# Per-step choice of which state indices send the third sequence's accumulation to ScalarE and GpSimd, with the semaphore counts rebuilt as prefix sums

A Trainium2 kernel in raw Bass, reviewed for correctness before it was run.

## The reference

~~~python
import numpy as np
import jax
import jax.numpy as jnp
def _softmax(x, axis=-1):
    return jax.nn.softmax(x, axis=axis)
def _gelu(x):
    return jax.nn.gelu(x, approximate=True)
def _silu(x):
    return jax.nn.silu(x)
def _sigmoid(x):
    return jax.nn.sigmoid(x)
def _layernorm(x, axis=-1, eps=1e-05):
    m = jnp.mean(x, axis=axis, keepdims=True)
    v = jnp.var(x, axis=axis, keepdims=True)
    return (x - m) / jnp.sqrt(v + eps)
def _scatter_add(tgt, idx, src, axis=0):
    return tgt.at[idx].add(src)
def _segment_sum(src, seg, n):
    return jax.ops.segment_sum(src, seg, n)
kernel_name = 'mk_decoder_postln_d1_seqx_r4_422b66'
def setup_inputs(seed: int=0):
    np.random.seed(seed)
    _w = jnp.asarray
    def _rec_inputs():
        import jax
        import jax.numpy as jnp
        _rk = jax.random.key(seed)
        x = -0.0003929 + 0.9999 * jax.random.normal(jax.random.fold_in(_rk, 1), (16, 128, 1024), jnp.float32)
        _lenS = 128 - jax.random.randint(jax.random.fold_in(_rk, 7), (16,), 0, max(1, 128 // 4) + 1, jnp.int32)
        _lenS2 = 128 - jax.random.randint(jax.random.fold_in(_rk, 8), (16,), 0, max(1, 128 // 4) + 1, jnp.int32)
        _ctx_4096P = jax.random.normal(jax.random.fold_in(_rk, 11), (16, 16, 1024), jnp.float32)
        _ctx_4096c = jax.random.dirichlet(jax.random.fold_in(_rk, 511), 0.3 * jnp.ones((16,), jnp.float32), (16, 128))
        _ctx_4096t = jnp.einsum('bsk,bkd->bsd', _ctx_4096c, _ctx_4096P)
        _ctx_4096t = _ctx_4096t * jax.lax.rsqrt(jnp.mean(jnp.square(_ctx_4096t)) + 1e-12) * 0.953939
        ctx_4096 = 2.81802e-05 + 1.00001 * (_ctx_4096t + 0.3 * jax.random.normal(jax.random.fold_in(_rk, 611), (16, 128, 1024), jnp.float32))
        return (x, ctx_4096)
    x, ctx_4096 = _rec_inputs()
    def _L0_attn_setup():
        import jax, jax.numpy as jnp
        import numpy as np
        H = 1024
        D_IN = 2048
        N = 16
        K = 4
        R = 64
        EPS = 1e-06
        def rms_forward(x, eps=EPS):
            xf = x.astype(jnp.float32)
            var = jnp.mean(xf * xf, axis=-1, keepdims=True)
            return (xf * jax.lax.rsqrt(var + eps)).astype(x.dtype)
        key = jax.random.key(seed)
        ks = jax.random.split(key, 10)
        s = 0.02
        hidden_states = jax.random.normal(ks[0], (2, 256, H), dtype=jnp.float32)
        W_in = jax.random.normal(ks[1], (2 * D_IN, H), dtype=jnp.float32) * s
        conv_w = jax.random.normal(ks[2], (D_IN, K), dtype=jnp.float32) * 0.2
        conv_b = jax.random.normal(ks[3], (D_IN,), dtype=jnp.float32) * 0.02
        W_x = jax.random.normal(ks[4], (R + 2 * N, D_IN), dtype=jnp.float32) * s
        W_dt = jax.random.normal(ks[5], (D_IN, R), dtype=jnp.float32) * s
        b_dt = jax.random.normal(ks[6], (D_IN,), dtype=jnp.float32) * 0.02
        A_log = jnp.log(jnp.broadcast_to(jnp.arange(1, N + 1, dtype=jnp.float32)[None, :], (D_IN, N)))
        D = jnp.ones((D_IN,), dtype=jnp.float32)
        W_out = jax.random.normal(ks[7], (H, D_IN), dtype=jnp.float32) * s
        return {'hidden_states': hidden_states, 'W_in': W_in, 'conv_w': conv_w, 'conv_b': conv_b, 'W_x': W_x, 'W_dt': W_dt, 'b_dt': b_dt, 'A_log': A_log, 'D': D, 'W_out': W_out}
    _L0_attn_all = _L0_attn_setup()
    _L0_attn_in = {k: v for k, v in _L0_attn_all.items() if k in ('W_in', 'conv_w', 'conv_b', 'W_x', 'W_dt', 'b_dt', 'A_log', 'D', 'W_out')}
    del _L0_attn_all
    def _L0_xattn_setup():
        import jax, jax.numpy as jnp
        import numpy as np
        DIM = 128
        HEADS = 8
        DIM_HEAD = 64
        HIDDEN = HEADS * DIM_HEAD
        SCALE = DIM_HEAD ** (-0.5)
        key = jax.random.key(seed)
        ks = jax.random.split(key, 9)
        b, n = (8, 1024)
        std = 1.0 / np.sqrt(DIM)
        return {'q': jax.random.normal(ks[0], (b, DIM, n), jnp.float32), 'k': jax.random.normal(ks[1], (b, DIM, n), jnp.float32), 'v': jax.random.normal(ks[2], (b, DIM, n), jnp.float32), 'Wq': jax.random.normal(ks[3], (HIDDEN, DIM), jnp.float32) * std, 'Wk': jax.random.normal(ks[4], (HIDDEN, DIM), jnp.float32) * std, 'Wv': jax.random.normal(ks[5], (HIDDEN, DIM), jnp.float32) * std, 'Wo': jax.random.normal(ks[6], (DIM, HIDDEN), jnp.float32) * (1.0 / np.sqrt(HIDDEN)), 'bo': jax.random.normal(ks[7], (DIM,), jnp.float32) * 0.01, 'g': jnp.ones((1, DIM, 1), jnp.float32)}
    _L0_xattn_all = _L0_xattn_setup()
    _L0_xattn_in = {k: v for k, v in _L0_xattn_all.items() if k in ('Wq', 'Wk', 'Wv', 'Wo', 'bo', 'g')}
    del _L0_xattn_all
    def _L0_ffn_setup():
        import jax, jax.numpy as jnp
        import numpy as np
        LORA_SCALE = 16.0 / jnp.sqrt(16.0)
        TOP_K = 2
        key = jax.random.key(seed)
        k1, k2, k3, k4 = jax.random.split(key, 4)
        B_, S, D, O, E, R = (4, 512, 1024, 1024, 4, 16)
        x = jax.random.normal(k1, (B_, S, D), dtype=jnp.float32)
        router_w = jax.random.normal(k2, (E, D), dtype=jnp.float32) * 0.02
        A = jax.random.normal(k3, (E, R, D), dtype=jnp.float32) * 0.02
        B = jax.random.normal(k4, (O,), dtype=jnp.float32)
        B = jax.random.normal(k4, (E, O, R), dtype=jnp.float32) * 0.02
        return {'x': x, 'router_w': router_w, 'A': A, 'B': B}
    _L0_ffn_all = _L0_ffn_setup()
    _L0_ffn_in = {k: v for k, v in _L0_ffn_all.items() if k in ('router_w', 'A', 'B')}
    del _L0_ffn_all
    return {'x': x, 'ctx_4096': ctx_4096, 'L0_attn_W_in': _L0_attn_in['W_in'], 'L0_attn_conv_w': _L0_attn_in['conv_w'], 'L0_attn_conv_b': _L0_attn_in['conv_b'], 'L0_attn_W_x': _L0_attn_in['W_x'], 'L0_attn_W_dt': _L0_attn_in['W_dt'], 'L0_attn_b_dt': _L0_attn_in['b_dt'], 'L0_attn_A_log': _L0_attn_in['A_log'], 'L0_attn_D': _L0_attn_in['D'], 'L0_attn_W_out': _L0_attn_in['W_out'], 'L0_xattn_Wq': _L0_xattn_in['Wq'], 'L0_xattn_Wk': _L0_xattn_in['Wk'], 'L0_xattn_Wv': _L0_xattn_in['Wv'], 'L0_xattn_Wo': _L0_xattn_in['Wo'], 'L0_xattn_bo': _L0_xattn_in['bo'], 'L0_xattn_g': _L0_xattn_in['g'], 'L0_ffn_router_w': _L0_ffn_in['router_w'], 'L0_ffn_A': _L0_ffn_in['A'], 'L0_ffn_B': _L0_ffn_in['B']}
def reference(x, ctx_4096, L0_attn_W_in, L0_attn_conv_w, L0_attn_conv_b, L0_attn_W_x, L0_attn_W_dt, L0_attn_b_dt, L0_attn_A_log, L0_attn_D, L0_attn_W_out, L0_xattn_Wq, L0_xattn_Wk, L0_xattn_Wv, L0_xattn_Wo, L0_xattn_bo, L0_xattn_g, L0_ffn_router_w, L0_ffn_A, L0_ffn_B):
    import jax
    import jax.numpy as jnp
    def _L0_attn_ref(hidden_states, W_in, conv_w, conv_b, W_x, W_dt, b_dt, A_log, D, W_out):
        import jax, jax.numpy as jnp
        import numpy as np
        H = 1024
        D_IN = 2048
        N = 16
        K = 4
        R = 64
        EPS = 1e-06
        def rms_forward(x, eps=EPS):
            xf = x.astype(jnp.float32)
            var = jnp.mean(xf * xf, axis=-1, keepdims=True)
            return (xf * jax.lax.rsqrt(var + eps)).astype(x.dtype)
        b, L, _ = hidden_states.shape
        proj = hidden_states @ W_in.T
        x, gate = (proj[..., :D_IN], proj[..., D_IN:])
        xpad = jnp.pad(x, ((0, 0), (K - 1, 0), (0, 0)))
        xc = conv_b
        for j in range(K):
            xc = xc + conv_w[:, j] * xpad[:, j:j + L, :]
        x = jax.nn.silu(xc)
        ssm = x @ W_x.T
        ts, Bm, Cm = (ssm[..., :R], ssm[..., R:R + N], ssm[..., R + N:])
        ts = rms_forward(ts)
        Bm = rms_forward(Bm)
        Cm = rms_forward(Cm)
        dt = jax.nn.softplus(ts @ W_dt.T + b_dt)
        A = -jnp.exp(A_log.astype(jnp.float32))
        def step(state, inp):
            dt_t, B_t, C_t, u_t = inp
            dA = jnp.exp(dt_t[..., None] * A)
            state = state * dA + (dt_t * u_t)[..., None] * B_t[:, None, :]
            y = jnp.einsum('bdn,bn->bd', state, C_t)
            return (state, y)
        init = jnp.zeros((b, D_IN, N), dtype=jnp.float32)
        xs = (dt.transpose(1, 0, 2), Bm.transpose(1, 0, 2), Cm.transpose(1, 0, 2), x.transpose(1, 0, 2))
        _, ys = jax.lax.scan(step, init, xs)
        y = ys.transpose(1, 0, 2) + x * D
        y = y * jax.nn.silu(gate)
        return y @ W_out.T
    def _L0_xattn_ref(q, k, v, Wq, Wk, Wv, Wo, bo, g):
        import jax, jax.numpy as jnp
        import numpy as np
        DIM = 128
        HEADS = 8
        DIM_HEAD = 64
        HIDDEN = HEADS * DIM_HEAD
        SCALE = DIM_HEAD ** (-0.5)
        b = q.shape[0]
        qh = jnp.einsum('bcn,oc->bon', q, Wq).reshape(b, HEADS, DIM_HEAD, -1)
        kh = jnp.einsum('bcn,oc->bon', k, Wk).reshape(b, HEADS, DIM_HEAD, -1)
        vh = jnp.einsum('bcn,oc->bon', v, Wv).reshape(b, HEADS, DIM_HEAD, -1)
        qh = jax.nn.softmax(qh, axis=-2) * SCALE
        kh = jax.nn.softmax(kh, axis=-1)
        context = jnp.einsum('bhdn,bhen->bhde', kh, vh)
        out = jnp.einsum('bhde,bhdn->bhen', context, qh)
        out = out.reshape(b, HIDDEN, -1)
        out = jnp.einsum('bcn,oc->bon', out, Wo) + bo[None, :, None]
        norm = jnp.maximum(jnp.sqrt(jnp.sum(out * out, axis=1, keepdims=True)), 1e-12)
        return out / norm * g * np.sqrt(DIM)
    def _L0_ffn_ref(x, router_w, A, B):
        import jax, jax.numpy as jnp
        import numpy as np
        LORA_SCALE = 16.0 / jnp.sqrt(16.0)
        TOP_K = 2
        D = x.shape[-1]
        flat = x.reshape(-1, D)
        logits = flat @ router_w.T
        topk_vals, topk_idx = jax.lax.top_k(logits, TOP_K)
        sparse = jnp.full_like(logits, -jnp.inf)
        rows = jnp.arange(logits.shape[0])[:, None]
        sparse = sparse.at[rows, topk_idx].set(topk_vals)
        gates = jax.nn.softmax(sparse, axis=-1)
        mid = jnp.einsum('tf,erf->ter', flat, A)
        all_deltas = jnp.einsum('ter,eor->teo', mid, B) * LORA_SCALE
        delta = jnp.einsum('te,teo->to', gates, all_deltas)
        return delta.reshape(*x.shape[:-1], -1)
    x = _layernorm(x + _L0_attn_ref(x, L0_attn_W_in, L0_attn_conv_w, L0_attn_conv_b, L0_attn_W_x, L0_attn_W_dt, L0_attn_b_dt, L0_attn_A_log, L0_attn_D, L0_attn_W_out), axis=-1)
    x = _layernorm(x + _L0_xattn_ref(x, ctx_4096, ctx_4096, L0_xattn_Wq, L0_xattn_Wk, L0_xattn_Wv, L0_xattn_Wo, L0_xattn_bo, L0_xattn_g), axis=-1)
    x = _layernorm(x + _L0_ffn_ref(x, L0_ffn_router_w, L0_ffn_A, L0_ffn_B), axis=-1)
    return x
_drawn_inputs = setup_inputs
def setup_inputs(seed=0):
    import zlib
    import numpy as np
    out = dict(_drawn_inputs(seed))
    spreads = {'L0_attn_D': (1.0, 0.6), 'L0_xattn_g': (1.0, 0.2)}
    factors = {'L0_attn_conv_b': 2.869, 'L0_attn_W_dt': 2.726, 'L0_attn_b_dt': 21.689}
    for name, (base, spread) in spreads.items():
        noise = np.random.default_rng([zlib.crc32(name.encode()), seed]).standard_normal(out[name].shape)
        drawn = base * np.exp(spread * noise) if base else spread * noise
        out[name] = jnp.asarray(drawn.astype(out[name].dtype))
    for name, factor in factors.items():
        out[name] = (out[name] * factor).astype(out[name].dtype)
    return out
~~~

## The kernel before

This version passed the check below.

Parts that the change does not touch are left out, as marked.

~~~python
from contextlib import ExitStack
import numpy as np
import concourse.bass as bass
from concourse import mybir
ALU = mybir.AluOpType
ACT = mybir.ActivationFunctionType
F32 = mybir.dt.float32
AX_X = mybir.AxisListType.X
LN_EXP_SET = "natural_log_exp_and_others"
P = 128
BATCH, SEQ, H = 16, 128, 1024
TOK = BATCH * SEQ
D_IN, N, R = 2048, 16, 64
DT = D_IN // P
KC = H // P
GB = 4
GT = GB * SEQ
NG = TOK // GT
QD = 4
NQ = DT // QD
NS = NG * NQ
TT = TOK // P
SS = R + 2 * N
HEADS, DH = 8, 64
HID = HEADS * DH
OT = HID // P
NT = H // P
NE, ER = 4, 16
RA = NE + NE * ER
SLOTS = NT + 3
KEY_SLOTS = (3, 5, 7, 9)
HALF = 512
LN_EPS, RMS_EPS = 1e-5, 1e-6
GATE_STEPS = 12
PROJ = ((0, R), (R, R + N), (R + N, SS))
OWN = GB - 1
ONE = 1
SPLIT = OWN - 1
SHARED = (0, 3, 6, 9, 12)
KEPT = OWN * N - len(SHARED)
LEAD = 5 * QD
ORDER = ["Z0 X0 Z1 D0 X1 D1 Z2 D2 O0 O1 O2 O3 D3 X2 Z3 X3 O4 O5 O6 O7".split()] * (NQ - 1) + \
    ["Z0 X0 O0 O1 O2 O3 D0 Z1 D1 X1 D2 Z2 D3 X2 Z3 X3 O4 O5 O6 O7".split()]
STEPS = {"Z": KC, "X": KC, "O": QD, "D": 1}
EVEN = [(6, 3), (2, 2), (2, 3), (3, 4), (2, 3), (4, 4), (2, 3), (3, 4), (3, 3), (3, 3), (3, 3), (3, 4), (2, 3), (2, 3),
        (4, 4), (3, 4)]
LATE = [(6, 3), (2, 2), (3, 3), (3, 4), (3, 3), (3, 3), (2, 3), (2, 3), (4, 4), (2, 3), (3, 3), (3, 4), (2, 3), (3, 3),
        (4, 4), (3, 4)]
SIZES = [sum(EVEN, ())] * (NQ - 1) + [sum(LATE, ())]
SPACE = 100
FREED = {"X": "conv_done", "Z": "z_exp", "O": "r_added", "D": "dt_ok", "Y": "fin"}
def has_x(s):
    return 0 <= s and LEAD + QD * s < NG * DT
def job(s, name):
    kind, i = name[0], int(name[1])
    if kind == "X":
        return ("X", LEAD + QD * s + i) if has_x(s) else None
    if kind == "O":
        return ("O", 2 * QD * (s - 1) + i) if s > 0 else None
    if kind == "D":
        return ("D", QD * (s + 1) + i) if s + 1 < NS else None
    return kind, QD * s + i
def kept(s, n, b):
    return KEPT * s + OWN * n - sum(v < n for v in SHARED) + b + 1 - (b == SPLIT and n in SHARED)
def shared(s, n):
    return len(SHARED) * s + sum(v <= n for v in SHARED)
def jobs():
    found = [("X", m) for m in range(LEAD)] + [("D", i) for i in range(QD)]
    for s in range(NS):
        found += [j for j in (job(s, name) for name in ORDER[s % NQ]) if j]
        found += [("Y", QD * s + i) for i in range(QD)]
    return found + [("O", 2 * QD * (NS - 1) + c) for c in range(2 * QD)]
JOBS = jobs()
PLACE = {j: k for k, j in enumerate(JOBS)}
TILES = [j for j in JOBS if j[0] in "XZ"]
TILE = {j: w for w, j in enumerate(TILES)}
SEMS = """const_loaded taps_loaded pool_const zeroed rows_set a_exp a_neg da_zero
xz_loaded0 xz_loaded1 xx_loaded0 xx_loaded1 w_loaded0 w_loaded1 w_loaded2 w_loaded3 w_half
x_mm conv_base conv_tap conv_done sx_exp sx_ln sx_ok u_ok u_stored0 u_stored1 u_stored2
ss_mm ss_added ss_square ss_sum ss_mean ss_ln ss_rstd ss_normed bt_mm bt_rows b_stored
wdt_loaded wo_loaded u_loaded0 u_loaded1 r_loaded brep_loaded0 brep_loaded1 brep_loaded2
dt_mm dt_abs dt_exp dt_ln dt_ok dtu_ok cg_ok exp_ok bm_ok scan_ok t_done acc_ok part_ok sum_ok part2_ok sum2_ok yt_mm fin1 fin
z_mm z_copied z_exp z_ln z_sig z_ok o_mm r_added ln_stats ln_aggr ln_eps ln_rstd ln_shift ln_ok x1_stored
p2_const ones_set ph_mm ph_ok gs_ok cn_loaded ct_loaded x1_loaded xres_loaded out_stored
k_mm k_max k_neg k_exp et_mm et_ok g_mm g_ok rk1 rk2 mt_mm mt_ok
q_mm q_max q_sub q_exp q_sum q_rec q_norm qt_mm qs_ok out_mm sq_ok
ssq_mm ssq_ln rnorm_ok y2a y2_ok l2_stats l2_aggr l2_eps l2_rstd x2_ok x2t_mm x2t_ok
ra_mm gate_step lg_neg gate_exp mg_ok mgt_mm mgt_ok delta_mm x3_add x3_ok""".split()
def program(nc, a, out):
    u_d = nc.dram_tensor("u_scratch", (DT, P, TOK), F32, kind="Internal").ap()
    b_d = nc.dram_tensor("b_scratch", (N, TOK), F32, kind="Internal").ap()
    x1_d = nc.dram_tensor("x1_scratch", (BATCH, P, H), F32, kind="Internal").ap()
    with ExitStack() as ctx:
        def sb(name, shape):
            return ctx.enter_context(nc.sbuf_tensor(name, shape, F32))
        S = {name: ctx.enter_context(nc.semaphore(name)) for name in SEMS}
# ... lines 97 to 100 left out
        def at(off, *dims):
            v = arena[:, off:off + int(np.prod(dims))]
            if len(dims) == 1:
                return v
            names = "abcd"[:len(dims)]
            return v.rearrange("p (%s) -> p %s" % (" ".join(names), " ".join(names)),
                               **dict(zip(names[1:], dims[1:])))
        brep = [at(1024 * i, 2, GT) for i in range(3)]
# ... lines 109 to 178 left out
        banks = [ctx.enter_context(nc.psum_tensor(f"banks{i}", [P, 2 * HALF], F32)) for i in range(4)]
        def bank(i):
            return banks[i // 2][:, (i % 2) * HALF:(i % 2 + 1) * HALF]
        def home(kind, i):
            return bank(4 + PLACE[kind, i] % 4)
        def by_seq(ap):
            return ap.rearrange("p (b t) -> p b t", b=GB)
        def of_tok(g):
            return slice(g * GT, (g + 1) * GT)
        consts0 = [(wxT, "WxT"), (a_sb[:, :, :], "A_log"), (dsk[:, :], "D")]
        consts2 = [(wq, "WqT"), (wk, "WkT"), (wvh[0:DH], "Wvh"), (woh[0:DH], "Woh"), (rat, "RAT"),
                   (bful[0:NE * ER, :], "Bf"), (bov[:, 0:1], "bo"), (bov[:, 1:2], "g")]
        C0, C2 = 16 * len(consts0), 16 * len(consts2)
        def sync_weights(sp, kind, i, h):
            w = TILE[kind, i]
            if w >= 2 and h == 0:
                sp.wait_ge(S["w_half"], w - 1)
            elif w >= 2:
                before, last = TILES[w - 2]
                sp.wait_ge(S["x_mm" if before == "X" else "z_mm"], last + 1)
            dst = wr[w % 2][:, 4 * h:4 * h + 4, :].rearrange("p k m -> p (k m)")
            if kind == "X":
                src = a["WinX"][i % DT][:, HALF * h:HALF * (h + 1)]
            else:
                src = a["WinZ"][i % DT][:, 4 * h:4 * h + 4, :].rearrange("p k m -> p (k m)")
            sp.dma_start(dst, src).then_inc(S[f"w_loaded{2 * (w % 2) + h}"], 16)
        def sync_ahead(sp, kind, i, h):
            w = TILE[kind, i] + 2
            if w < len(TILES):
                sync_weights(sp, *TILES[w], h)
        def sync_xz(sp, g, h):
# ... lines 210 to 236 left out
        def sync_b(sp, s, j):
            if s == NS:
                return
            g = s // NQ
            after(sp, "bm_ok", N * s + 2 * j + 2 - 6)
# ... lines 242 to 245 left out
        def sync_wo(sp, s, h):
            if s == 0:
                return
            after(sp, "o_mm", 8 * (s - 1) + 4 * h)
            dst = wo
# ... lines 251 to 266 left out
        def sync_step(sp, s):
            g, q = divmod(s, NQ)
            more, mine = s + 1 < NS, has_x(s)
            Z = [QD * s + i for i in range(QD)]
            X = [LEAD + QD * s + i for i in range(QD)]
# ... lines 272 to 277 left out
            sync_ahead(sp, "Z", Z[0], 1)
            if has_x(s - 1) or s == 0:
                sync_store_u(sp, LEAD + QD * s - 1)
            if mine:
# ... lines 282 to 285 left out
            if q < NQ - 1:
# ... lines 287 to 302 left out
                sync_wo(sp, s, 1)
            else:
                if more:
                    sync_rows(sp, g + 1)
# ... lines 307 to 347 left out
        def sync_seq(sp, b, store=None, context=True):
# ... lines 349 to 352 left out
            sp.dma_start(cT, a["ctxT"][bass.ds(b, 1)].rearrange("a p n c -> (a p) n c"))\
                .then_inc(S["ct_loaded"], 16)
            if store is not None:
                sync_store(sp, store)
            if context:
# ... lines 358 to 365 left out
        def pe_tile(pe, kind, i, k):
            w = TILE[kind, i]
            g = i // DT
            early = kind == "X" and g == 0
            x, name = (xz, "xz_loaded") if kind == "Z" or early else (xx, "xx_loaded")
            if k == 0:
                pe_room(pe, kind, i)
            if k % 4 == 0:
                pe.wait_ge(S[f"w_loaded{2 * (w % 2) + k // 4}"], 16 * (w // 2 + 1))
                pe.wait_ge(S[f"{name}{k // 4}"], 16 * (g if name == "xx_loaded" else g + 1))
            last = nc.tensor.matmul(home(kind, i), wr[w % 2][:, k, :], x[:, k, :], start=(k == 0),
                                    stop=(k == KC - 1))
            if k == 3:
                last.then_inc(S["w_half"], 1)
            if k == KC - 1:
                last.then_inc(S["x_mm" if kind == "X" else "z_mm"], 1)
        def pe_dt(pe, i):
            s = i // QD
# ... lines 384 to 388 left out
        def pe_out(pe, i, k):
            s, c = divmod(i, 8)
            h, b = divmod(c, GB)
            if k == 0:
                pe_room(pe, "O", i)
                pe.wait_ge(S["fin"], QD * (s + 1))
                pe.wait_ge(S["wo_loaded"], 16 * (2 * s + h + 1))
            w = wo_end if s == NS - 1 and h == 1 else wo
            last = nc.tensor.matmul(home("O", i), yq[:, k, b * P:(b + 1) * P], w[:, k, :],
                                    start=(k == 0), stop=(k == QD - 1))
# ... lines 399 to 415 left out
        def pe_filler(pe, s, p):
            sizes = SIZES[s % NQ]
            lo, hi = sum(sizes[:p]), sum(sizes[:p + 1])
            start = 0
            for name in ORDER[s % NQ]:
                found = job(s, name)
                for k in range(STEPS[name[0]]):
                    if lo <= start + k < hi and found:
                        kind, i = found
                        if kind == "D":
                            pe_dt(pe, i)
                        elif kind == "O":
                            pe_out(pe, i, k)
                        else:
                            pe_tile(pe, kind, i, k)
                start += STEPS[name[0]]
            assert start == SPACE
        def pe_step(pe, s):
            g, q = divmod(s, NQ)
            for n in range(N):
                U = N * s + n
                def turn(b):
                    if b == 1:
                        after(pe, "part_ok", U)
                    elif b > 1:
                        pe.wait_ge(S["acc_ok"], kept(s, n, b - 2))
                    elif U and (n - 1) % N in SHARED:
                        pe.wait_ge(S["part2_ok"], shared((U - 1) // N, (U - 1) % N))
                    elif U:
                        pe.wait_ge(S["acc_ok"], kept((U - 1) // N, (U - 1) % N, SPLIT))
                    for i in range(QD):
                        last = nc.tensor.transpose(bank(2 + b % 2)[:, i * P:(i + 1) * P],
                                                   hb[n % 4][:, i * GT + b * P:i * GT + (b + 1) * P],
                                                   ident[:, :])
                    last.then_inc(S["t_done"], 1)
                pe.wait_ge(S["scan_ok"], QD * (U + 1))
                if n == 2 and (has_x(s - 1) or s == 0):
                    pe.wait_ge(S["ss_added"], (LEAD + QD * s) // 2)
                if n == 5 and q == NQ - 1 and s + 1 < NS:
                    pe.wait_ge(S["bt_rows"], g + 2)
                if n == 12 and has_x(s):
                    pe.wait_ge(S["ss_added"], (LEAD + QD * s) // 2 + 1)
                turn(0)
                turn(1)
                pe_filler(pe, s, 2 * n)
                turn(2)
                turn(3)
                if n == 1 and (has_x(s - 1) or s == 0):
                    pe.wait_ge(S["acc_ok"], kept(s, n, SPLIT))
                    pe_ssm(pe, (LEAD + QD * s) // 2 - 1)
                if n == 4 and q == NQ - 1 and s + 1 < NS:
                    pe.wait_ge(S["acc_ok"], kept(s, n, SPLIT))
                    pe_rows(pe, g + 1)
                if n == 11 and has_x(s):
                    pe.wait_ge(S["acc_ok"], kept(s, n, SPLIT))
                    pe_ssm(pe, (LEAD + QD * s) // 2)
                pe_filler(pe, s, 2 * n + 1)
            pe.wait_ge(S["acc_ok"], KEPT * (s + 1))
            pe.wait_ge(S["sum_ok"], (N - 1) * (s + 1))
            pe.wait_ge(S["sum2_ok"], (len(SHARED) - 1) * (s + 1))
            for i in range(QD):
                pe_room(pe, "Y", QD * s + i)
                y = home("Y", QD * s + i)
                for b in (0, 1, OWN):
                    nc.tensor.transpose(y[:, b * P:(b + 1) * P], acc[:, b, i * P:(i + 1) * P], ident[:, :])
                nc.tensor.matmul(y[:, SPLIT * P:OWN * P], acc[:, SPLIT, i * P:(i + 1) * P], ident[:, :],
                                 start=True, stop=False)
                last = nc.tensor.matmul(y[:, SPLIT * P:OWN * P], acc2[:, i * P:(i + 1) * P], ident[:, :],
                                        start=False, stop=True)
                last.then_inc(S["yt_mm"], 1)
        def pe_keys(pe, b, o):
            if o == 0:
                pe.wait_ge(S["cn_loaded"], 16 * b + 16)
            else:
                pe.wait_ge(S["k_exp"], 4 * b + o)
            for h in range(2):
                last = nc.tensor.matmul(bank(2 + h), wk[:, o * P:(o + 1) * P],
                                        cn[:, h * HALF:(h + 1) * HALF], start=True, stop=True)
            last.then_inc(S["k_mm"], 1)
        def pe_keys_turn(pe, b, t):
            if t == 0:
                pe.wait_ge(S["k_exp"], 4 * b + 4)
                pe.wait_ge(S["qs_ok"], 8 * b)
            elif t == 1:
                pe.wait_ge(S["mt_ok"], b)
            else:
                pe.wait_ge(S["et_ok"], 8 * b + t - 1)
            dst = bank(4 + 2 * (t % 2))
# ... lines 504 to 529 left out
        def pe_query_turn(pe, b, r):
            pe.wait_ge(S["q_norm"], 8 * b + r + 1)
            if r == 0:
                pe.wait_ge(S["et_ok"], 8 * b + 7)
            else:
                pe.wait_ge(S["qs_ok"], 8 * b + r)
            for o in range(OT):
# ... lines 537 to 539 left out
        def pe_sequence(pe, b, keys, tail):
            for t in range(SLOTS):
                if t < NT:
                    pe_query(pe, b, t)
                if keys and t in KEY_SLOTS:
                    pe_keys(pe, b + 1, KEY_SLOTS.index(t))
                if t < 4:
                    pe_keys_turn(pe, b, 2 * t)
# ... lines 548 to 593 left out
        PE_TAIL = {
# ... lines 595 to 599 left out
        PE_TAIL_LATE = {5: pe_x2_turn, 6: pe_router, 8: pe_gated}
# ... lines 601 to 652 left out
            act.wait_ge(S["ss_rstd"], g + 1)
            for b in range(GB):
                nc.scalar.activation(ssn[:, b, lo:hi], ssacc[:, b, lo:hi], ACT.Copy, scale=ss3[:, j, b:b + 1])\
                    .then_inc(S["ss_normed"], 1)
        def act_ss(act, g):
            act.wait_ge(S["ss_mean"], 2 * (g + 1))
            nc.scalar.activation(ss3[:, :, :], ss3[:, :, :], ACT.Ln).then_inc(S["ss_ln"], 1)
            act.wait_ge(S["ss_ln"], g + 1)
            nc.scalar.activation(ss3[:, :, :], ss3[:, :, :], ACT.Exp, scale=-0.5).then_inc(S["ss_rstd"], 1)
        def act_ln_apply(act, g, t):
            act.wait_ge(S["ln_shift"], g + 1)
            nc.scalar.activation(rbuf[:, t, :], rbuf[:, t, :], ACT.Identity, bias=nm1[:, t:t + 1],
                                 scale=ve1[:, t:t + 1]).then_inc(S["ln_ok"], 1)
        def act_part(act, s, n):
            act.wait_ge(S["t_done"], QD * (N * s + n + 1))
            if n == 0:
                after(act, "yt_mm", QD * s)
                act.wait_ge(S["cg_ok"], s // NQ + 1)
                dst = acc[:, OWN, :]
            else:
                after(act, "sum_ok", (N - 1) * s + max(n - 2, 0))
                dst = part[:, n % 2, :]
            nc.scalar.activation(dst, bank(3), ACT.Identity, scale=cg[:, OWN, n:n + 1])\
                .then_inc(S["part_ok"], 1)
        def act_part2(act, s, n):
            k = SHARED.index(n)
            act.wait_ge(S["t_done"], QD * (N * s + n) + SPLIT + 1)
            if k == 0:
                after(act, "yt_mm", QD * s)
                act.wait_ge(S["cg_ok"], s // NQ + 1)
                dst = acc2
            else:
                after(act, "sum2_ok", (len(SHARED) - 1) * s + k - 2)
                dst = part2[:, k % 2, :]
            nc.scalar.activation(dst, bank(2), ACT.Identity, scale=cg[:, SPLIT, n:n + 1])\
                .then_inc(S["part2_ok"], 1)
        def act_between(act, s, n, slot):
            g, q = divmod(s, NQ)
            more, mine, mined = s + 1 < NS, has_x(s), has_x(s - 1)
            Z, D = QD * s, QD * (s + 1)
            X = LEAD + QD * s
            e = 4 * n + slot
            if mined and e == 1:
                act_base(act, X - 1)
            if (mined or s == 0) and e == 5:
                act_x_exp(act, X - 1)
                act_x_ln(act, X - 1)
            if (mined or s == 0) and e == 6:
                act_x_sig(act, X - 1)
            if e == 16:
                act_z_copy(act, Z)
            if e == 17:
                if q == NQ - 1 and more:
                    act_ss_square(act, g + 1)
                act_z_exp(act, Z)
                act_z_ln(act, Z)
            if e == 18:
                act_z_sig(act, Z)
            if mine and e == 20:
                act_base(act, X)
            if q == 1 and g > 0 and e in (21, 22, 23, 27):
                act_ln_apply(act, g - 1, (21, 22, 23, 27).index(e))
            if mine and e == 28:
                act_x_exp(act, X)
# ... lines 717 to 720 left out
            if q < NQ - 1:
# ... lines 722 to 760 left out
                if e == 49:
                    act_dt_exp(act, D + 3)
                    act_dt_ln(act, D + 3)
            else:
                if more and e == 21:
                    act_ss(act, g + 1)
# ... lines 767 to 815 left out
            if mine and e == 57:
                act_x_exp(act, X + 2)
                act_x_ln(act, X + 2)
            if mine and e == 58:
                act_x_sig(act, X + 2)
            if e == 60:
                act_z_copy(act, Z + 3)
            if e == 61:
                act_z_exp(act, Z + 3)
                act_z_ln(act, Z + 3)
            if e == 62:
                act_z_sig(act, Z + 3)
        def act_step(act, s):
            q = s % NQ
            for n in range(N):
                U = N * s + n
                for i in range(QD):
                    if n == 0:
                        act.wait_ge(S["dt_ok"], QD * s + i + 1)
                    after(act, "scan_ok", QD * U + i - 1)
                    nc.scalar.activation(by_seq(bank(i % 2))[:, :, 1:SEQ],
                                         by_seq(dt[s % 2][:, i, :])[:, :, 1:SEQ], ACT.Exp,
                                         scale=a_sb[:, QD * q + i, n:n + 1]).then_inc(S["exp_ok"], 1)
                    act_between(act, s, n, i)
                if U >= 2:
                    if (U - 2) % N in SHARED:
                        act_part2(act, (U - 2) // N, (U - 2) % N)
                    act_part(act, (U - 2) // N, (U - 2) % N)
        def act_keys(act, b, o):
            act.wait_ge(S["k_neg"], 4 * b + o + 1)
            if o == 0:
                act.wait_ge(S["et_mm"], 8 * b)
                act.wait_ge(S["rk1"], b)
            nc.scalar.activation(ek[:, o, :], banks[1][:, :], ACT.Exp, bias=nkm[:, o:o + 1],
                                 accum_out=ksum[:, o:o + 1]).then_inc(S["k_exp"], 1)
        def act_sequence(act, b, keys, tail):
            for t in range(SLOTS):
                if t < 4:
                    for r in (2 * t, 2 * t + 1):
                        act.wait_ge(S["et_mm"], 8 * b + r + 1)
                        if r == 0:
                            act.wait_ge(S["g_mm"], b)
                        nc.scalar.activation(ekT[:, r, :], bank(4 + 2 * (r % 2)), ACT.Copy)\
                            .then_inc(S["et_ok"], 1)
                if keys and t - 1 in KEY_SLOTS:
                    act_keys(act, b + 1, KEY_SLOTS.index(t - 1))
                if t < NT:
                    act.wait_ge(S["q_sub"], 8 * b + t + 1)
                    nc.scalar.activation(qe[:, t, :], qe[:, t, :], ACT.Exp).then_inc(S["q_exp"], 1)
                if tail and t in ACT_TAIL:
                    ACT_TAIL[t](act, b - 1)
# ... lines 867 to 905 left out
                    .then_inc(S["x2t_ok"], 1)
        def act_gate(act, b):
            act.wait_ge(S["lg_neg"], b + 1)
            nc.scalar.activation(lex[:, :], lg[:, :], ACT.Exp, bias=nlm[:, :]).then_inc(S["gate_exp"], 1)
        def act_gated_turned(act, b):
            act.wait_ge(S["mgt_mm"], b + 1)
            nc.scalar.activation(mgT, bank(7)[:, 0:P], ACT.Copy).then_inc(S["mgt_ok"], 1)
        ACT_TAIL = {
            0: lambda act, b: act_attended(act, b, 0),
            1: lambda act, b: act_attended(act, b, 1),
            2: act_norm,
            7: act_gate,
        }
        ACT_TAIL_LATE = {5: act_x2_turned, 8: act_gated_turned}
        def pool_rstd(pool, g):
            pool.wait_ge(S["ln_eps"], g + 1)
            nc.gpsimd.tensor_tensor(ve1[:, :], ve1[:, :], mhalf[:, 0:GB], ALU.pow).then_inc(S["ln_rstd"], 1)
        def pool_sums(pool, s, n):
            if n == 0:
                return
            pool.wait_ge(S["part_ok"], N * s + n + 1)
            after(pool, "sum_ok", (N - 1) * s + n - 1)
            v = acc[:, OWN, :]
            nc.gpsimd.tensor_tensor(v, v, part[:, n % 2, :], ALU.add).then_inc(S["sum_ok"], 1)
        def pool_sums2(pool, s, n):
            k = SHARED.index(n)
            if k == 0:
                return
            pool.wait_ge(S["part2_ok"], shared(s, n))
            after(pool, "sum2_ok", (len(SHARED) - 1) * s + k - 1)
            nc.gpsimd.tensor_tensor(acc2, acc2, part2[:, k % 2, :], ALU.add).then_inc(S["sum2_ok"], 1)
        def pool_u(pool, m):
            pool.wait_ge(S["sx_ok"], m + 1)
            nc.gpsimd.tensor_tensor(cv[m % 3], cv[m % 3], sgx, ALU.mult).then_inc(S["u_ok"], 1)
        def pool_z(pool, j):
            v = zs[:, j % QD, :]
            pool.wait_ge(S["z_sig"], j + 1)
            nc.gpsimd.tensor_tensor(v, v, sgz, ALU.mult).then_inc(S["z_ok"], 1)
        def pool_step(pool, s):
            g, q = divmod(s, NQ)
            mine, mined = has_x(s), has_x(s - 1)
            Z, X = QD * s, LEAD + QD * s
            pool.wait_ge(S["dt_ok"], QD * (s + 1))
            pool.wait_ge(S[f"u_loaded{s % 2}"], 16 * (s // 2 + 1))
            after(pool, "bm_ok", N * s)
            nc.gpsimd.tensor_tensor(dtu, dt[s % 2], uq[s % 2], ALU.mult).then_inc(S["dtu_ok"], 1)
            pool.wait_ge(S["dtu_ok"], s + 1)
            for n in range(N):
                U = N * s + n
                if U >= 4:
                    pool_sums(pool, (U - 4) // N, (U - 4) % N)
                    if (U - 4) % N in SHARED:
                        pool_sums2(pool, (U - 4) // N, (U - 4) % N)
                if n == 1 and s > 0:
                    pool_z(pool, Z - 1)
                if n == 1 and mined:
                    pool_u(pool, X - 2)
                if n == 3 and (mined or s == 0):
                    pool_u(pool, X - 1)
                if n == 6:
                    pool_z(pool, Z)
                if n == (8 if q < NQ - 1 else 11):
                    pool_z(pool, Z + 1)
                if n == 10 and mine:
                    pool_u(pool, X)
                if n == (12 if q < NQ - 1 else 14):
                    pool_z(pool, Z + 2)
                if n == 13 and mine:
                    pool_u(pool, X + 1)
                pair = U // 2
                if n % 2 == 0:
                    pool.wait_ge(S[f"brep_loaded{pair % 3}"], 16 * (pair // 3 + 1))
                after(pool, "t_done", QD * (U - 3))
                nc.gpsimd.tensor_tensor(
                    hb[n % 4].rearrange("p (i t) -> p i t", i=QD), dtu,
                    brep[pair % 3][:, n % 2:n % 2 + 1, :].broadcast_to([P, QD, GT]), ALU.mult)\
                    .then_inc(S["bm_ok"], 1)
# ... lines 983 to 998 left out
        def dve_taps(dve, m):
            dve.wait_ge(S["conv_base"], m + 1)
            c = by_seq(cv[m % 3])
            for sh in range(1, 4):
                if sh > 1:
                    dve.wait_ge(S["conv_tap"], 2 * m + sh - 1)
                last = nc.vector.scalar_tensor_tensor(
                    c[:, :, sh:SEQ], by_seq(home("X", m))[:, :, 0:SEQ - sh], taps[:, m % DT, 3 - sh:4 - sh],
                    c[:, :, sh:SEQ], ALU.mult, ALU.add)
                last.then_inc(S["conv_tap" if sh < 3 else "conv_done"], 1)
        def dve_ss_add(dve, p):
            v = ssacc.rearrange("p b s -> p (b s)")
            dve.wait_ge(S["ss_mm"], p + 1)
            if p % (DT // 2) == 0:
                last = nc.vector.tensor_copy(v, bank(2)[:, 0:GB * SS])
            else:
                dve.wait_ge(S["ss_added"], p)
                last = nc.vector.tensor_tensor(v, v, bank(2)[:, 0:GB * SS], ALU.add)
# ... lines 1017 to 1029 left out
            after(dve, "dt_mm", DT * g)
            after(dve, "b_stored", 16 * g)
            nc.vector.tensor_copy(tsb[0:SS, :], bank(2)[0:SS, :]).then_inc(S["bt_rows"], 1)
        def dve_dt(dve, j):
            d = dt[j // QD % 2][:, j % QD, :]
            dve.wait_ge(S["dt_ln"], j + 1)
            nc.vector.scalar_tensor_tensor(d, home("D", j), 0.0, d, ALU.max, ALU.add)\
                .then_inc(S["dt_ok"], 1)
        def dve_scan(dve, U, i):
            if i == 0:
                dve.wait_ge(S["bm_ok"], U + 1)
            dve.wait_ge(S["exp_ok"], QD * U + i + 1)
            h = hb[U % 4][:, i * GT:(i + 1) * GT]
            nc.vector.tensor_tensor_scan(h, bank(i % 2), h, 0.0, ALU.mult, ALU.add)\
                .then_inc(S["scan_ok"], 1)
        def dve_acc(dve, s, n, b):
            fresh = n == (1 if b == SPLIT else 0)
            dve.wait_ge(S["t_done"], QD * (N * s + n) + b + 1)
            c = cg[:, b, n:n + 1]
            if n == 0 and b == 0:
                after(dve, "yt_mm", QD * s)
                dve.wait_ge(S["cg_ok"], s // NQ + 1)
            if fresh:
                last = nc.vector.tensor_scalar(acc[:, b, :], bank(2 + b % 2), c, None, ALU.mult)
            else:
                before = n - 2 if b == SPLIT and n - 1 in SHARED else n - 1
                dve.wait_ge(S["acc_ok"], kept(s, before, b))
                last = nc.vector.scalar_tensor_tensor(acc[:, b, :], bank(2 + b % 2), c, acc[:, b, :],
                                                      ALU.mult, ALU.add)
            last.then_inc(S["acc_ok"], 1)
        def dve_out(dve, s, c):
            i = 8 * (s - 1) + c
            h, b = divmod(c, GB)
            v = rbuf[:, b, h * HALF:(h + 1) * HALF]
            if c == 0 and (s - 1) % NQ == 0:
                dve.wait_ge(S["r_loaded"], 16 * ((s - 1) // NQ + 1))
            dve.wait_ge(S["o_mm"], i + 1)
            after(dve, "r_added", 8 * (s - 1))
            nc.vector.tensor_tensor(v, home("O", i), v, ALU.add).then_inc(S["r_added"], 1)
        def dve_ln_stats(dve, g):
            dve.wait_ge(S["r_added"], 8 * NQ * (g + 1))
            for t in range(GB):
                for h in range(2):
                    nc.vector.bn_stats(st1[:, t, h, :], rbuf[:, t, h * HALF:(h + 1) * HALF])\
                        .then_inc(S["ln_stats"], 1)
            dve.wait_ge(S["ln_stats"], 8 * g + 8)
            nc.vector.memset(idle[:, :], 0.0)
            for t in range(GB):
                nc.vector.bn_aggr(mv1[:, t, :], st1[:, t, :, :].rearrange("p a s -> p (a s)"))\
                    .then_inc(S["ln_aggr"], 1)
            dve.wait_ge(S["ln_aggr"], 4 * g + 4)
# ... lines 1081 to 1086 left out
        def dve_between(dve, s, n):
            g, q = divmod(s, NQ)
            more, mine, mined = s + 1 < NS, has_x(s), has_x(s - 1)
            D, X = QD * (s + 1), LEAD + QD * s
            late = q == NQ - 1
            if n == 0 and q == 1 and g > 0:
                dve_ln_stats(dve, g - 1)
            if n == 1 and (mined or s == 0):
                dve_ss_add(dve, X // 2 - 1)
            if n == 2 and late and more:
                dve_ss_stats(dve, g + 1)
            if n == 2 and q == 1 and g > 0:
                dve_ln_shift(dve, g - 1)
            if n == 4 and late and more:
                dve_rows(dve, g + 1)
            if n == 3 and mine:
                dve_taps(dve, X)
            if n == (8 if late else 5) and mine:
                dve_taps(dve, X + 1)
            if n == 11 and mine:
                dve_ss_add(dve, X // 2)
                dve_taps(dve, X + 2)
            if n == 14 and mine:
                dve_taps(dve, X + 3)
            if more:
                for i in range(QD):
                    if n == ((6, 8, 10, 11) if late else (5, 6, 7, 10))[i]:
                        dve_dt(dve, D + i)
            if s > 0:
                for c in range(7):
                    if n == ((3, 4, 4, 5) if late else (7, 8, 9, 9))[c] if c < 4 else n == (14, 15, 15)[c - 4]:
                        dve_out(dve, s, c)
        def dve_step(dve, s):
            if s % NQ == 0:
                after(dve, "acc_ok", KEPT * s)
                after(dve, "part_ok", N * s)
                after(dve, "part2_ok", len(SHARED) * s)
                nc.vector.tensor_copy(cg[:, :, :], ssn[:, :, R + N:SS]).then_inc(S["cg_ok"], 1)
            for n in range(N):
                U = N * s + n
                for part in range(2):
                    for b in range(2 * part, min(2 * part + 2, OWN)):
                        if b != SPLIT or n not in SHARED:
                            dve_acc(dve, s, n, b)
                    if U + 2 < N * NS:
                        for i in (2 * part, 2 * part + 1):
                            dve_scan(dve, U + 2, i)
                dve_between(dve, s, n)
            if s > 0:
                dve_out(dve, s, 7)
            def skip(i):
                dve.wait_ge(S["yt_mm"], QD * s + i + 1)
                d = QD * (s % NQ) + i
                y = home("Y", QD * s + i)
                nc.vector.scalar_tensor_tensor(y, uq[s % 2][:, i, :], dsk[:, d:d + 1], y, ALU.mult, ALU.add)\
                    .then_inc(S["fin1"], 1)
            after(dve, "o_mm", 8 * s)
            skip(0)
            for i in range(QD):
                if i < QD - 1:
                    skip(i + 1)
                dve.wait_ge(S["z_ok"], QD * s + i + 1)
                dve.wait_ge(S["fin1"], QD * s + i + 1)
                nc.vector.tensor_tensor(yq[:, i, :], home("Y", QD * s + i), zs[:, i, :], ALU.mult)\
                    .then_inc(S["fin"], 1)
        def dve_keys(dve, b, o):
            dve.wait_ge(S["k_mm"], 4 * b + o + 1)
            nc.vector.tensor_reduce(km[:, o:o + 1], banks[1][:, :], AX_X, ALU.max).then_inc(S["k_max"], 1)
# ... lines 1155 to 1171 left out
        def dve_sequence(dve, b, keys, tail):
# ... lines 1173 to 1190 left out
            for t in range(SLOTS):
# ... lines 1192 to 1197 left out
                if keys and t in KEY_SLOTS:
                    dve_keys(dve, b + 1, KEY_SLOTS.index(t))
                if tail and t in DVE_TAIL:
                    DVE_TAIL[t](dve, b - 1)
# ... lines 1202 to 1269 left out
        DVE_TAIL = {
# ... lines 1271 to 1402 left out
            act_sequence(act, BATCH - 1, keys=False, tail=True)
            for _, part in sorted({**ACT_TAIL, **ACT_TAIL_LATE}.items()):
                part(act, BATCH - 1)
        @block.gpsimd
        def _(pool):
            nc.gpsimd.memset(ident[:, :], 0.0)
            nc.gpsimd.memset(mhalf[:, :], -0.5)
            nc.gpsimd.memset(upper[:, :, :], 0.0)
            nc.gpsimd.memset(lower[:, :, :], 0.0).then_inc(S["zeroed"], 1)
            pool.wait_ge(S["zeroed"], 1)
            for e in range(NE):
                if e < NE - 1:
                    nc.gpsimd.memset(upper[:, e, e + 1:NE], 1.0)
                if e > 0:
                    nc.gpsimd.memset(lower[:, e, 0:e], 1.0)
            nc.gpsimd.affine_select(out=ident[:, :], in_=ident[:, :], compare_op=ALU.not_equal, fill=1.0,
                                    base=0, pattern=[[-1, P]], channel_multiplier=1)\
                .then_inc(S["pool_const"], 1)
            for m in range(LEAD - 1):
                pool_u(pool, m)
            for s in range(NS):
                pool_step(pool, s)
            pool_z(pool, QD * NS - 1)
            for n in range(N - 4, N):
                pool_sums(pool, NS - 1, n)
                if n in SHARED:
                    pool_sums2(pool, NS - 1, n)
            pool.wait_ge(S["fin"], QD * NS)
            nc.gpsimd.memset(ones, 1.0).then_inc(S["ones_set"], 1)
            pool_sequence(pool, 0, tail=False)
            pool_rstd(pool, NG - 1)
            with nc.gpsimd.Fori(1, BATCH) as b:
                pool_sequence(pool, b, tail=True)
            pool_rstd2(pool, BATCH - 1, 0)
            pool_rstd2(pool, BATCH - 1, 1)
        @block.vector
        def _(dve):
            dve.sem_inc(S["x3_add"], ONE)
            nc.vector.memset(wdt[R:P, :], 0.0).then_inc(S["rows_set"], 1)
            nc.vector.memset(tsb[SS:P, :], 1.0).then_inc(S["rows_set"], 1)
            for i in range(2):
                last = nc.vector.memset(by_seq(bank(i))[:, :, 0:1], 0.0)
            last.then_inc(S["da_zero"], 1)
            for m in range(LEAD):
                dve_taps(dve, m)
                if m == 1:
                    dve.wait_ge(S["a_exp"], 1)
                    nc.vector.tensor_scalar(a_sb[:, :, :], a_sb[:, :, :], -1.0, None, ALU.mult)\
                        .then_inc(S["a_neg"], 1)
                if m % 2 == 1 and m >= 3:
                    dve_ss_add(dve, (m - 3) // 2)
# ... lines 1454 to 1486 left out
def _layouts(i):
# ... lines 1488 to 1496 left out
    heads = lambda w: f(w.reshape(HEADS, DH, P).transpose(1, 0, 2))
    return {
        "xT": f(tok.T.reshape(KC, P, TOK).transpose(1, 0, 2)),
        "x": f(x.reshape(NG, GB, SEQ, H).transpose(0, 2, 1, 3)),
# ... lines 1501 to 1521 left out
def kernel(**inputs):
# ... lines 1523 to 1526 left out
    aps = {k[3:]: nc.dram_tensor(k, v.shape, mybir.dt.from_np(v.dtype), kind="ExternalInput").ap()
           for k, v in arrays.items()}
    out = nc.dram_tensor("out", (BATCH, SEQ, H), F32, kind="ExternalOutput").ap()
    program(nc, aps, out)
    r = run_bass_kernel_spmd(nc, [arrays], core_ids=[0])
    return r.results[0]["out"]
~~~

## The change

In the scan phase, each state index's product for sequence `SPLIT` is accumulated either by VectorE into `acc` or by ScalarE and GpSimd into `acc2`. The change makes that choice per step. The first eleven steps keep indices 0, 3, 6, 9 and 12, and the last five, for which `has_x(s)` is false, lend all eight even indices and so relieve VectorE. `SHARED` becomes a list over steps, and the prefix tables `KEPT` and `LENT` replace the constant multiples in the wait values.

~~~diff
--- before.py
+++ after.py
@@ -35,10 +35,11 @@
 PROJ = ((0, R), (R, R + N), (R + N, SS))
 OWN = GB - 1
 ONE = 1
 SPLIT = OWN - 1
-SHARED = (0, 3, 6, 9, 12)
-KEPT = OWN * N - len(SHARED)
+SHARED = [(0, 3, 6, 9, 12) if s < NS - 5 else tuple(range(0, N, 2)) for s in range(NS)]
+KEPT = [OWN * N * s - sum(map(len, SHARED[:s])) for s in range(NS + 1)]
+LENT = [sum(map(len, SHARED[:s])) for s in range(NS + 1)]
 LEAD = 5 * QD
 ORDER = ["Z0 X0 Z1 D0 X1 D1 Z2 D2 O0 O1 O2 O3 D3 X2 Z3 X3 O4 O5 O6 O7".split()] * (NQ - 1) + \
     ["Z0 X0 O0 O1 O2 O3 D0 Z1 D1 X1 D2 Z2 D3 X2 Z3 X3 O4 O5 O6 O7".split()]
 STEPS = {"Z": KC, "X": KC, "O": QD, "D": 1}
@@ -60,11 +61,11 @@
     if kind == "D":
         return ("D", QD * (s + 1) + i) if s + 1 < NS else None
     return kind, QD * s + i
 def kept(s, n, b):
-    return KEPT * s + OWN * n - sum(v < n for v in SHARED) + b + 1 - (b == SPLIT and n in SHARED)
+    return KEPT[s] + OWN * n - sum(v < n for v in SHARED[s]) + b + 1 - (b == SPLIT and n in SHARED[s])
 def shared(s, n):
-    return len(SHARED) * s + sum(v <= n for v in SHARED)
+    return LENT[s] + sum(v <= n for v in SHARED[s])
 def jobs():
     found = [("X", m) for m in range(LEAD)] + [("D", i) for i in range(QD)]
     for s in range(NS):
         found += [j for j in (job(s, name) for name in ORDER[s % NQ]) if j]
@@ -438,9 +439,9 @@
                     if b == 1:
                         after(pe, "part_ok", U)
                     elif b > 1:
                         pe.wait_ge(S["acc_ok"], kept(s, n, b - 2))
-                    elif U and (n - 1) % N in SHARED:
+                    elif U and (n - 1) % N in SHARED[(U - 1) // N]:
                         pe.wait_ge(S["part2_ok"], shared((U - 1) // N, (U - 1) % N))
                     elif U:
                         pe.wait_ge(S["acc_ok"], kept((U - 1) // N, (U - 1) % N, SPLIT))
                     for i in range(QD):
@@ -469,11 +470,11 @@
                 if n == 11 and has_x(s):
                     pe.wait_ge(S["acc_ok"], kept(s, n, SPLIT))
                     pe_ssm(pe, (LEAD + QD * s) // 2)
                 pe_filler(pe, s, 2 * n + 1)
-            pe.wait_ge(S["acc_ok"], KEPT * (s + 1))
+            pe.wait_ge(S["acc_ok"], KEPT[s + 1])
             pe.wait_ge(S["sum_ok"], (N - 1) * (s + 1))
-            pe.wait_ge(S["sum2_ok"], (len(SHARED) - 1) * (s + 1))
+            pe.wait_ge(S["sum2_ok"], LENT[s + 1] - s - 1)
             for i in range(QD):
                 pe_room(pe, "Y", QD * s + i)
                 y = home("Y", QD * s + i)
                 for b in (0, 1, OWN):
@@ -674,16 +675,16 @@
                 dst = part[:, n % 2, :]
             nc.scalar.activation(dst, bank(3), ACT.Identity, scale=cg[:, OWN, n:n + 1])\
                 .then_inc(S["part_ok"], 1)
         def act_part2(act, s, n):
-            k = SHARED.index(n)
+            k = SHARED[s].index(n)
             act.wait_ge(S["t_done"], QD * (N * s + n) + SPLIT + 1)
             if k == 0:
                 after(act, "yt_mm", QD * s)
                 act.wait_ge(S["cg_ok"], s // NQ + 1)
                 dst = acc2
             else:
-                after(act, "sum2_ok", (len(SHARED) - 1) * s + k - 2)
+                after(act, "sum2_ok", LENT[s] - s + k - 2)
                 dst = part2[:, k % 2, :]
             nc.scalar.activation(dst, bank(2), ACT.Identity, scale=cg[:, SPLIT, n:n + 1])\
                 .then_inc(S["part2_ok"], 1)
         def act_between(act, s, n, slot):
@@ -837,9 +838,9 @@
                                          by_seq(dt[s % 2][:, i, :])[:, :, 1:SEQ], ACT.Exp,
                                          scale=a_sb[:, QD * q + i, n:n + 1]).then_inc(S["exp_ok"], 1)
                     act_between(act, s, n, i)
                 if U >= 2:
-                    if (U - 2) % N in SHARED:
+                    if (U - 2) % N in SHARED[(U - 2) // N]:
                         act_part2(act, (U - 2) // N, (U - 2) % N)
                     act_part(act, (U - 2) // N, (U - 2) % N)
         def act_keys(act, b, o):
             act.wait_ge(S["k_neg"], 4 * b + o + 1)
@@ -927,13 +928,13 @@
             after(pool, "sum_ok", (N - 1) * s + n - 1)
             v = acc[:, OWN, :]
             nc.gpsimd.tensor_tensor(v, v, part[:, n % 2, :], ALU.add).then_inc(S["sum_ok"], 1)
         def pool_sums2(pool, s, n):
-            k = SHARED.index(n)
+            k = SHARED[s].index(n)
             if k == 0:
                 return
             pool.wait_ge(S["part2_ok"], shared(s, n))
-            after(pool, "sum2_ok", (len(SHARED) - 1) * s + k - 1)
+            after(pool, "sum2_ok", LENT[s] - s + k - 1)
             nc.gpsimd.tensor_tensor(acc2, acc2, part2[:, k % 2, :], ALU.add).then_inc(S["sum2_ok"], 1)
         def pool_u(pool, m):
             pool.wait_ge(S["sx_ok"], m + 1)
             nc.gpsimd.tensor_tensor(cv[m % 3], cv[m % 3], sgx, ALU.mult).then_inc(S["u_ok"], 1)
@@ -953,9 +954,9 @@
             for n in range(N):
                 U = N * s + n
                 if U >= 4:
                     pool_sums(pool, (U - 4) // N, (U - 4) % N)
-                    if (U - 4) % N in SHARED:
+                    if (U - 4) % N in SHARED[(U - 4) // N]:
                         pool_sums2(pool, (U - 4) // N, (U - 4) % N)
                 if n == 1 and s > 0:
                     pool_z(pool, Z - 1)
                 if n == 1 and mined:
@@ -1051,9 +1052,9 @@
                 dve.wait_ge(S["cg_ok"], s // NQ + 1)
             if fresh:
                 last = nc.vector.tensor_scalar(acc[:, b, :], bank(2 + b % 2), c, None, ALU.mult)
             else:
-                before = n - 2 if b == SPLIT and n - 1 in SHARED else n - 1
+                before = n - 2 if b == SPLIT and n - 1 in SHARED[s] else n - 1
                 dve.wait_ge(S["acc_ok"], kept(s, before, b))
                 last = nc.vector.scalar_tensor_tensor(acc[:, b, :], bank(2 + b % 2), c, acc[:, b, :],
                                                       ALU.mult, ALU.add)
             last.then_inc(S["acc_ok"], 1)
@@ -1117,17 +1118,17 @@
                     if n == ((3, 4, 4, 5) if late else (7, 8, 9, 9))[c] if c < 4 else n == (14, 15, 15)[c - 4]:
                         dve_out(dve, s, c)
         def dve_step(dve, s):
             if s % NQ == 0:
-                after(dve, "acc_ok", KEPT * s)
+                after(dve, "acc_ok", KEPT[s])
                 after(dve, "part_ok", N * s)
-                after(dve, "part2_ok", len(SHARED) * s)
+                after(dve, "part2_ok", LENT[s])
                 nc.vector.tensor_copy(cg[:, :, :], ssn[:, :, R + N:SS]).then_inc(S["cg_ok"], 1)
             for n in range(N):
                 U = N * s + n
                 for part in range(2):
                     for b in range(2 * part, min(2 * part + 2, OWN)):
-                        if b != SPLIT or n not in SHARED:
+                        if b != SPLIT or n not in SHARED[s]:
                             dve_acc(dve, s, n, b)
                     if U + 2 < N * NS:
                         for i in (2 * part, 2 * part + 1):
                             dve_scan(dve, U + 2, i)
@@ -1424,9 +1425,9 @@
                 pool_step(pool, s)
             pool_z(pool, QD * NS - 1)
             for n in range(N - 4, N):
                 pool_sums(pool, NS - 1, n)
-                if n in SHARED:
+                if n in SHARED[NS - 1]:
                     pool_sums2(pool, NS - 1, n)
             pool.wait_ge(S["fin"], QD * NS)
             nc.gpsimd.memset(ones, 1.0).then_inc(S["ones_set"], 1)
             pool_sequence(pool, 0, tail=False)
~~~

## The check

The check is the build for the chip, then a run in the instruction-level simulator with its race detector on. The run must end, and the outputs must be finite and agree with the reference within bounds. The ways it can end:

A. it passes
B. a data race: two accesses to the same memory (SBUF, PSUM or DRAM) that nothing orders, a PSUM bank conflict among them
C. a semaphore race: a wait that different increments can meet, or an increment or clear that is not ordered with a wait and can change what the wait sees
D. deadlock or hang: instructions wait on each other for ever, whether the build finds the cycle, the simulator stops, or the run times out
E. NaN or inf turns up in an output or on the way
F. wrong values: finite, but they differ from the reference by more than the check allows
G. a read of memory that was never written or still holds another tile's data, or an access out of bounds
H. the build refuses the kernel: no space, an operand or instruction that the hardware rules do not allow, or a check of the builder such as low-precision accumulation
I. the chip stops the program with an error

## The review, before the run

Constants: NS = 16, so steps 11 to 15 take the even set. `LENT[11]` = 55, `LENT[16]` = 95, `KEPT[11]` = 473 and `KEPT[16]` = 673.

**Checked and safe**
- VectorE chain: an odd n at `SPLIT` uses `before = n - 2`. The fresh write stays at n = 1, which is in neither set.
- End of step: `kept(s, 15, SPLIT)` equals `KEPT[s + 1]` (45 - 8 + 3 = 40 per new step).
- `sum2_ok`: each step adds len - 1, so `LENT[s] - s` is the right base.
- `part2` reuse: the eighth item now ends in slot 1. The next step's k = 1 waits for one sum too few on its own count. ScalarE's k = 0 has already waited for `after(act, "yt_mm", QD * s)`, and TensorE raises `yt_mm` only after all sums of the previous step. It is ordered transitively.
- `cg` reload at step 12: `part2_ok` of `LENT[12]` needs item (11, 14). ScalarE issues it after the exponentials of (12, 0), whose scans VectorE has already run. There is no cycle.
- `pe_ssm` at n = 1 and n = 11: both are odd, so the `acc_ok` wait still means that VectorE has read bank 2.

**Bank 2 at `pe_rows`: least trusted**
- The third borrower of bank 2 is `if n == 4 and q == NQ - 1 and s + 1 < NS`, which runs at s = 3, 7 and 11. The old set avoided index 4; the even set contains it, and s = 11 is the first step that uses the even set.
- The only guard visible there is `pe.wait_ge(S["acc_ok"], kept(s, n, SPLIT))`.
- With 4 lent, `kept(11, 4, 2)` = 473 + 12 - 2 + 3 - 1 = 485. `kept(11, 4, 1)` is also 485. The wait therefore proves only that VectorE consumed b = 1. It says nothing about `act_part2(11, 4)`, ScalarE's read of `bank(2)`.
- ScalarE issues that read at the end of its n = 6 trip, after slot e = 27. It waits on `t_done`, raised by `turn(2)` before `pe_rows`.
- `pe_rows` fills bank 2, because `dve_rows` copies `bank(2)[0:SS, :]`. It must also need `ss_normed`, whose calls are hidden. They follow `act_ss` at e = 21.
- VectorE stalls in `dve_rows` at n = 4 with scans done through n = 6, so ScalarE cannot pass e = 29. Only normalisation placed at e = 28 or 29 would order the two accesses. Slots just after 21 are far likelier.
- The `part2_ok` wait that would protect bank 2 comes at `turn(0)` of n = 5, after the overwrite.
- TensorE's write and VectorE's copy are thus both unordered against ScalarE's read of the same bank and partitions. The Trainium skill's PSUM page calls for semaphore guards by bank and quadrant and reports colliding readers returning wrong data. Here the lent product may simply be overwritten.

**End of the last step: a second fault**
- `act_step` handles item U - 2, so its final trip issues index 13 of step 15. Indices 14 and 15 fall to ScalarE's tail, which is hidden and unchanged.
- Before the change, `SHARED.index(14)` would have raised, so that tail cannot have called `act_part2` for 14. An unedited `n in SHARED` test would now compare an integer with tuples and be false.
- `part2_ok` therefore stops at 94. TensorE at (15, 15) waits for `shared(15, 14)` = 95, and so does `pool_sums2` in the GpSimd tail. The run would hang.

**Which comes first**
The unordered bank 2 access is at step 11 and the hang at step 15. A detector that reports as accesses happen stops at the first. One that reports only after the run would show the hang instead.

Numerics otherwise change only in summation order, and no shape changes.

Chances: A 1%, B 60%, C 2%, D 33%, E 1%, F 2%, G 0.5%, H 0.3%, I 0.2%.

Forecast: B

## The result

The version failed with a data race.

~~~text
PsumBankConflict: PSUM bank conflict (core 0): Activation READ(banks1) and the earlier PE WRITE(banks1) both use PSUM bank 2, partitions 0-31, and nothing orders them: the earlier instruction is PE instruction #4641 and engine Activation is only synchronized with PE instructions through #4633. Two engines may not access one 2048-byte PSUM bank within the same 32-partition quadrant at the same time, reads included and whether or not their bytes overlap (here partitions 0-95 on PE and 0-127 on Activation): the bank is one single-ported RAM per partition and the hardware does not arbitrate. On trn2 the NEFF runs to completion and NRT reports TRAINIUM_NC_ERROR_TYPE_PSUM_COLLISION (NRT_EXEC_COMPLETED_WITH_ERR, code 1004), a colliding read can return corrupted data and a colliding Activation or DVE write is mostly dropped; measured for every pairing of a PE write, an Activation read or write and a DVE read or write in one block, clean across quadrants and across banks. Order the two with a semaphore wait, or put them on different banks. (neuron-cc's scheduler fences such pairs, in a pass concourse does not run; Tile serializes the accesses to each PSUM bank.)
Prior Instruction I-8076 :  PE Matmult out=[dt.float32@banks1_set+384:[[1024, 96], [1, 128]]] in=[dt.float32@ident_set:[[128, 128], [1, 128]], dt.float32@arena_set+46752:[[47360, 128], [1, 96]]] start_tensor_calc=True stop_tensor_calc=True is_transpose=True tile_size=(128, 128) tile_position=(0, 0)  update:S[bt_mm]++1
Current Instruction I-14793 : ACT Activation wait:S[sum2_ok]>=44 out=[dt.float32@arena_set+3072:[[47360, 128], [1, 512]]] in=[dt.float32@banks1_set:[[1024, 128], [1, 512]], 0, dt.float32@cg_set+36:[[64, 128], [1, 1]], 0] func=ActivationFunctionType.Identity  update:S[part2_ok]++1
~~~

## The repair

A later version passed the same check. Against the failing version:

~~~diff
--- before.py
+++ after.py
@@ -30,19 +30,19 @@
 SLOTS = NT + 3
 KEY_SLOTS = (3, 5, 7, 9)
 HALF = 512
 LN_EPS, RMS_EPS = 1e-5, 1e-6
 GATE_STEPS = 12
 PROJ = ((0, R), (R, R + N), (R + N, SS))
 OWN = GB - 1
 ONE = 1
 SPLIT = OWN - 1
-SHARED = [(0, 3, 6, 9, 12) if s < NS - 5 else tuple(range(0, N, 2)) for s in range(NS)]
+SHARED = [(0, 3, 6, 9, 12) if s < NS - 5 else (0, 2, 5, 7, 9, 11, 13) for s in range(NS)]
 KEPT = [OWN * N * s - sum(map(len, SHARED[:s])) for s in range(NS + 1)]
 LENT = [sum(map(len, SHARED[:s])) for s in range(NS + 1)]
 LEAD = 5 * QD
 ORDER = ["Z0 X0 Z1 D0 X1 D1 Z2 D2 O0 O1 O2 O3 D3 X2 Z3 X3 O4 O5 O6 O7".split()] * (NQ - 1) + \
     ["Z0 X0 O0 O1 O2 O3 D0 Z1 D1 X1 D2 Z2 D3 X2 Z3 X3 O4 O5 O6 O7".split()]
 STEPS = {"Z": KC, "X": KC, "O": QD, "D": 1}
 EVEN = [(6, 3), (2, 2), (2, 3), (3, 4), (2, 3), (4, 4), (2, 3), (3, 4), (3, 3), (3, 3), (3, 3), (3, 4), (2, 3), (2, 3),
         (4, 4), (3, 4)]
 LATE = [(6, 3), (2, 2), (3, 3), (3, 4), (3, 3), (3, 3), (2, 3), (2, 3), (4, 4), (2, 3), (3, 3), (3, 4), (2, 3), (3, 3),
~~~

## Why

**Fault.** Two lines together cause it. The new `SHARED` gives steps 11 to 15 the set `tuple(range(0, N, 2))`, which contains index 4. In `pe_step`, `if n == 4 and q == NQ - 1 and s + 1 < NS:` lets `pe_rows` borrow bank 2, behind `pe.wait_ge(S["acc_ok"], kept(s, n, SPLIT))`.

With NQ = 4 and NS = 16, that block runs at s = 3, 7 and 11. The first two steps use the old set, which lacks 4. Step 11 is the only trip where the set and the borrowing meet.

**What the wait proves.** While VectorE reads bank 2 for `SPLIT`, the `acc_ok` count covers that read. Once index 4 is lent, `kept(11, 4, 2)` = 473 + 12 - 2 + 2 + 1 - 1 = 485, which equals `kept(11, 4, 1)`. The wait is met when VectorE has finished b = 1. ScalarE now does the b = 2 read, in `act_part2`, and announces it on `part2_ok`. TensorE's first wait for that count, in the lines shown, is at `turn(0)` of n = 5, after `pe_rows`.

**The message.** The ScalarE instruction can be pinned:
- It waits for `S[sum2_ok]>=44`. `LENT[s] - s + k - 2` with s = 11 and k = 2 is 55 - 11 + 2 - 2 = 44.
- Its scale is at `cg_set+36`. `cg[:, SPLIT, n:n + 1]` with 16 indices per sequence gives 32 + 4, so n = 4.

It is `act_part2(act, 11, 4)`. The other instruction is a 96-partition transpose at `banks1_set+384`, the fourth 128-column block of bank 2, and it raises `bt_mm`.

ScalarE is synchronised with PE through #4633, and the write is #4641. The `t_done` wait of `act_part2` covers `turn(2)`. The gap of eight fits four transposes of `turn(3)` and four of `pe_rows`, if waits are not numbered. In this run the PE write came first, so the transposed state that ScalarE was to read was already overwritten in partitions 0-95 of at least those columns.

**Repair.** The set for the last five steps becomes `(0, 2, 5, 7, 9, 11, 13)`. Leaving out 4 is what cures the race. VectorE reads b = 2 of index 4 again, and `kept(11, 4, 2)` = 473 + 12 - 2 + 3 = 486 is the increment of that read. The existing wait then guards the bank, so this is a real ordering and not a silenced check.

Index 11 may be lent although `pe_ssm` runs at n = 11, because `has_x(11)` asks whether 20 + 44 < 64, which is false. The n = 1 call still runs at s = 11, and 1 is not lent.

Replacing 6, 8, 10 and 12 by odd indices has nothing to do with this race. Dropping 14 does not affect it either. An alternative is to keep 4 lent and make TensorE wait for `part2_ok` at `shared(s, n)` before `pe_rows`. This was not run, and it would hang if any ScalarE slot up to e = 27, some of which are left out, needs TensorE work that comes after `pe_rows`.

**Not settled.** Whether lending 14 would have hung the end of step 15 was never reached. In the repair the last lent index, 13, is issued in the final trip of `act_step`, so the repair avoids that question without answering it.

## On a chip

It can do harm, since nothing fixes the order. If the PE write comes first, transposed rows stand where ScalarE expects the lent index's state, and an overlap in time is a bank collision, which the Trainium skill's PSUM page says ends with status 1004 and mostly wrong data for the colliding reader. This rests on that page, the tool message and the waits in the code; no chip run is shown.

## The review in hindsight

The forecast was right. The deciding step was listing who else uses bank 2 and evaluating the guard with numbers: "`kept(11, 4, 1)` is also 485. The wait therefore proves only that VectorE consumed b = 1." The tool named the very read, `act_part2` of step 11, index 4, against the write that raises `bt_mm`.

The review also looked for an ordering by another route, through the normalisation on ScalarE. It worked out that only slots e = 28 or 29 would supply one, and called earlier slots "far likelier". That was an estimate about lines that are left out, and it was marked as such. The run agrees, since nothing ordered the pair.

The 33% on a hang rested on 14 being lent while ScalarE's tail is unchanged. The race stopped the run first, so that concern is neither confirmed nor refuted. The placing of the two suspected faults, step 11 before step 15, was sound.

## What to carry to other kernels

When work moves from one engine to another, a semaphore count that used to mean "the buffer has been read" may stop covering that read, even if the wait value is recomputed without error. For every wait on the old engine's count, ask which read it stood for and which semaphore announces that read now. Then check the new index set against every trip on which something else borrows the same PSUM bank; a borrowing that happens on a few trips can meet the new set on only one.
